# A change to a kernel

A Trainium2 kernel in raw Bass. Each change is traced through the code before it is run; then its result is given, and at the end why.

## The inputs

The reference program's inputs, by name, type and shape:

~~~text
x: float32 [32, 128, 512]
cond_1024: float32 [32, 512]
L0_cond_Wx: float32 [512, 2048]
L0_cond_Wh: float32 [512, 2048]
L0_cond_b: float32 [2048]
L1_cond_W_z: float32 [512, 512]
L1_cond_U_z: float32 [512, 512]
L1_cond_C_z: float32 [512, 512]
L1_cond_b_z: float32 [512]
L1_cond_W_r: float32 [512, 512]
L1_cond_U_r: float32 [512, 512]
L1_cond_C_r: float32 [512, 512]
L1_cond_b_r: float32 [512]
L1_cond_W: float32 [512, 512]
L1_cond_U: float32 [512, 512]
L1_cond_C: float32 [512, 512]
L1_cond_b: float32 [512]
~~~

## The kernel

This version passes the check below. Parts that the changes do not touch are left out, as marked.

~~~python
import concourse.bass as bass
from concourse import mybir
from contextlib import ExitStack
def lstm_then_gru(nc, x, cond, wx, wh, b0, w_z, u_z, c_z, b_z, w_r, u_r, c_r, b_r, w_h, u_h, c_h, b_h, out):
    f32 = mybir.dt.float32
    f16 = mybir.dt.float16
    bf16 = mybir.dt.bfloat16
    i32 = mybir.dt.int32
    ALU = mybir.AluOpType
    ACT = mybir.ActivationFunctionType
    AX = mybir.AxisListType
    B, T, D = x.shape
    P = 128
    K = D // P
    J = P // B
    GL, GG = 4, 3
    U = 8
    LAG = 1
    FL, F = 4, 8
    Q = 4
    NG = T // Q
    HI, LO = 0, 1
    PASSES = [(HI, HI), (HI, LO), (LO, HI)]
    FW = 28
    NL = 4
    SLAB = 2048
    assert T % U == 0 and J == K == 4 and U == 2 * Q and F == 2 * Q and FL == Q == NL and FW % Q == 0
    EXPONENT = 0x7F800000
    TOP = 14
    DOWN = 32
    LEAST = 2.0 ** (-2 * (16 + DOWN))
    HALF_BITS = float((129 + 2 * DOWN) << 22)
    def inverse_bits(n):
        return float((2 * 127 + n) << 23)
    def natural(a, t, count=Q):
        return a[:, t:t + count, :].rearrange("b t (k j p) -> j b (t k) p", k=K, j=J)
    with ExitStack() as ctx:
        def sbuf(name, shape, dt=f32):
            return ctx.enter_context(nc.sbuf_tensor(name, shape, dt))
        def psum(name, shape, dt=f32):
            return ctx.enter_context(nc.psum_tensor(name, shape, dt))
        def sem(name):
            return ctx.enter_context(nc.semaphore(name))
# ... lines 44 to 60 left out
        def a_x(r): return sc[:, r, 0:1]
        def a_h(r): return sc[:, r, 1:2]
        def r_l(r): return sc[:, r, 2:3]
        def a_y(r): return sc[:, r, 3:4]
        def a_g(r): return sc[:, r, 4:5]
        def r_g(r): return sc[:, r, 5:6]
        term0 = sbuf("term0", [P, GL, P])
        term1 = sbuf("term1", [P, GG * P])
        x_nat = sbuf("x_nat", [P, 2, Q * P])
        xT = sbuf("xT", [P, 2, Q * P])
        x2T = sbuf("x2T", [P, 2, 2, Q * P], f16)
# ... lines 72 to 103 left out
        h0_in = sem("h0_in")
        x_in = [sem(f"x_in{n}") for n in range(2)]
        wx_in = [sem(f"wx_in{k}") for k in range(K)]
        wh_in = [sem(f"wh_in{k}") for k in range(K)]
        w1_in = [sem(f"w1_in{g}") for g in range(GG)]
        u1_in = [sem(f"u1_in{g}") for g in range(GG)]
# ... lines 110 to 132 left out
        raw_x = sem("raw_x")
# ... lines 134 to 137 left out
        xT_done = sem("xT_done")
# ... lines 139 to 170 left out
        g_lo = sem("g_lo")
        oT_done = sem("oT_done")
        o_done = sem("o_done")
        y_nat_done = sem("y_nat_done")
        block = ctx.enter_context(nc.Block())
        T_WH, T_W_SQUARES, T_U_SQUARES, T_WU_SCALE = 1, 2, 3, 4
        HALVES = 2
        assert LAG == 1 and T_WU_SCALE + 5 == F + LAG
        def ticks(tick):
            for t in range(T + LAG):
                tick(t, t % U, t // U)
        def runs_lstm(t):
            return t < T
        def runs_gru(t):
            return t >= LAG
        def rows(j):
            return slice(B * j, B * j + B)
        def place(area, n):
            flat = area[:].rearrange("p a k n -> p (a k n)") if area is wh2 else area[:].rearrange("p a k g n -> p (a k g n)")
            return flat[:, 2 * SLAB * n:2 * SLAB * (n + 1)].bitcast(f32)
        def by_gate(value):
            return value.rearrange("p (k n) -> p k n", k=K)
        wx_raw = [place(wh2, k) for k in range(K)]
        wh_raw = [place(w12, 0), place(w12, 1), place(w12, 2), place(u12, 0)]
        w_raw = [stage[:, g, :] for g in range(GG)]
        u_raw = [stage[:, GG + g, :] for g in range(GG)]
        c_raw = [place(u12, 1), place(u12, 2), o_area[:].rearrange("p a r n -> p (a r n)")]
        l_squared = x2T[:].rearrange("p r a n -> p (r a n)")
        g_squared = o_nat.rearrange("p r n -> p (r n)").bitcast(f16)
        N2 = SLAB // 2
        wx_again = [stage[:, k, :] for k in range(K)]
        b11, b12 = stage[:, 0:2, 0:N2], stage[:, 0:2, N2:]
        b21, b22 = stage[:, 2:4, 0:N2], stage[:, 2:4, N2:]
        t1, t3, t4, t2 = b11, b12, b21, b22
        N_T1, N_T3, N_T2, N_T4 = range(4)
        def parts(slab):
            return stage[:, slab, :].bitcast(f16).rearrange("p (a k n) -> p a k n", a=2, k=2)
        t_parts = [parts(4), parts(5), parts(0), parts(1)]
        t_whole = [t1, t3, t2, t4]
        pre = stage[:, 2, :].rearrange("p (t n) -> p t n", t=NL)
        xs = stage[:, 3, 0:Q * P]
        xs2 = stage[:, 3, Q * P:3 * Q * P].bitcast(f16).rearrange("p (r a n) -> p r a n", r=2, a=2)
        def blocks(x_group):
            v = x_group.rearrange("p (m s h c) -> p m s h c", m=2, s=2, h=2)
            return [v[:, :, a, b, :] for a in range(2) for b in range(2)]
        def in_pairs(n):
            return xs[:, P * n:P * n + P].rearrange("p (m c) -> p m c", m=2)
        T_AGAIN, T_MADE = 9, 12
        QUARTERS = 4
        T_HIGH = {12: (0,), 13: (1,), 14: (2, 3), 15: (4, 5), 16: (6, 7), 18: (8, 9), 19: (10, 11), 20: (12, 13), 21: (14,), 22: (15,)}
        T_LOW = {13: (0,), 14: (1,), 15: (2,), 16: (3, 4), 17: (5, 6), 18: (7,), 19: (8,), 20: (9, 10), 21: (11, 12), 22: (13, 14), 23: (15,)}
        NG_W = FW // Q
        assert max(T_LOW) <= FW - 5
        def quarter(area, p):
            return area[:, p % QUARTERS // 2, N2 // 2 * (p % 2):N2 // 2 * (p % 2 + 1)]
        @block.sync
        def _(sp):
            def load(t, r):
                for j in range(J):
                    sp.dma_start(x_nat[rows(j), r, :].rearrange("b (n p) -> b n p", p=B), natural(x, t)[j]
                                 ).then_inc(x_in[r], 16)
            def load_gate(to, w, done):
                sp.dma_start(by_gate(to), w.rearrange("(k p) n -> p k n", p=P)).then_inc(done, 16)
            for j in range(J // 2):
                sp.dma_start(x_nat[rows(j), 0, :].rearrange("b (n p) -> b n p", p=B), natural(x, 0)[j]).then_inc(x_in[0], 16)
            for k in range(K):
                sp.dma_start(wx_raw[k], wx[P * k:P * k + P, :]).then_inc(wx_in[k], 16)
            for k in range(K):
                sp.dma_start(wh_raw[k], wh[P * k:P * k + P, :]).then_inc(wh_in[k], 16)
            load(Q, 1)
            for g, w in enumerate((w_z, w_r, w_h)):
                load_gate(w_raw[g], w, w1_in[g])
            for g, w in enumerate((c_z, c_r, c_h)):
                load_gate(c_raw[g], w, c1_in[g])
            for g, w in enumerate((u_z, u_r, u_h)):
                load_gate(u_raw[g], w, u1_in[g])
            def store(t, r, group):
                sp.wait_ge(o_done, group + 1)
                for j in range(J):
                    sp.dma_start(natural(out, t)[j], o_nat[rows(j), r, :].rearrange("b (n p) -> b n p", p=B)
                                 ).then_inc(out_done[r], 16)
            def tick(t, n, i):
                q, r = n % Q, n // Q
                group = 2 * i + r
                if q == 0 and (group + 2 < NG):
                    sp.wait_ge(xT_done, group + 1)
                    load(t + 2 * Q, r)
                if t == T_AGAIN:
                    sp.wait_ge(cand_ps, F - 1)
                    sp.wait_ge(w1_split, HALVES * GG)
                    sp.wait_ge(u1_split, HALVES * GG)
                    for k in range(K):
                        sp.dma_start(wx_again[k], wx[P * k:P * k + P, :]).then_inc(again_in, 16)
                if q == Q - 1 and group >= 1:
                    store(Q * (group - 1), 1 - r, group - 1)
            ticks(tick)
            r = (NG - 1) % 2
            for t, count, done in ((T - Q, Q - 1, NG), (T - 1, 1, NG + 1)):
                sp.wait_ge(o_done, done)
                c = P * (t % Q)
                for j in range(J):
                    sp.dma_start(natural(out, t, count)[j], o_nat[rows(j), r, c:c + P * count].rearrange("b (n p) -> b n p", p=B)
                                 ).then_inc(out_done[r], 16)
            for r in range(2):
                sp.wait_ge(out_done[r], 16 * J * (NG // 2 + 1 + r))
        @block.gpsimd
        def _(pool):
            for j in range(J):
                pool.dma_start(h_nat[rows(j), :].rearrange("b (k p) -> b k p", k=K), cond.rearrange("b (k j p) -> j b k p", k=K, j=J)[j]
                               ).then_inc(h0_in, 16)
            for j in range(J):
                pool.dma_start(term0[rows(j), :, :].rearrange("b g (k p) -> b (g k) p", k=K),
                               b0.rearrange("(o n j p) -> j o n p", o=1, n=GL * K, j=J)[j].to_broadcast([B, GL * K, B])
                               ).then_inc(bias0_in, 16)
            for g, b in enumerate((b_z, b_r, b_h)):
                for j in range(J):
                    pool.dma_start(term1[rows(j), P * g:P * g + P].rearrange("b (k p) -> b k p", k=K),
                                   b.rearrange("(o k j p) -> j o k p", o=1, k=K, j=J)[j].to_broadcast([B, K, B])
                                   ).then_inc(bias1_in, 16)
            for r in range(2):
                pool.sem_inc(out_done[r], 16 * J)
            def add_out(s, m, group):
                pool.wait_ge(gT_done, s + 1)
                r, q = m // Q, m % Q
                if q == 0 and (s >= 2 * Q):
                    pool.wait_ge(o_done, group - 1)
                nc.gpsimd.tensor_tensor(oT[:, r, q, :], yT[:, q, :], gT[:, m % 2, :], ALU.add).then_inc(oT_done, 1)
            def make_t(n, k):
                to, of, less = ((t1, b12, b11), (t3, b22, b12), (t2, b22, t1), (t4, b21, t2))[n]
                if 2 * n + k >= 2:
                    pool.wait_ge(t_made, 2 * n + k - 1)
                nc.gpsimd.tensor_tensor(to[:, k, :], of[:, k, :], less[:, k, :], ALU.subtract).then_inc(t_made, 1)
            def make_s(r, group):
                a11, a12, a21, a22 = blocks(xT[:, r, :])
                s1, s2, s3, s4 = (in_pairs(m) for m in range(4))
                before = 4 * (group - NG_W)
                pool.wait_ge(xT_done, group + 1)
                if group > NG_W:
                    pool.wait_ge(xs_lo, group - NG_W)
                else:
                    pool.wait_ge(t_split, 4 * QUARTERS)
                nc.gpsimd.tensor_tensor(s1, a21, a22, ALU.add).then_inc(xs_done, 1)
                nc.gpsimd.tensor_tensor(s3, a11, a21, ALU.subtract).then_inc(xs_done, 1)
                pool.wait_ge(xs_done, before + 1)
                nc.gpsimd.tensor_tensor(s2, s1, a11, ALU.subtract).then_inc(xs_done, 1)
                pool.wait_ge(xs_done, before + 3)
                nc.gpsimd.tensor_tensor(s4, a12, s2, ALU.subtract).then_inc(xs_done, 1)
            def tick(t, n, i):
                q, r = n % Q, n // Q
                group = 2 * i + r
                if T_MADE <= t < T_MADE + 8:
                    if t == T_MADE:
                        pool.wait_ge(again_in, 16 * K)
                    pool.wait_ge(g_done, t - LAG + 1)
                    make_t((t - T_MADE) // 2, t % 2)
                if t > LAG:
                    m = (n - LAG - 1) % U
                    add_out(t - LAG - 1, m, (t - LAG - 1) // Q)
                if runs_lstm(t):
                    pool.wait_ge(hT_done, t + 1)
                    if q == 0:
                        pool.wait_ge(xT_done, group + 1)
                    if Q <= t < F + Q:
                        pool.wait_ge(zr_ps, t - Q + 1)
                        pool.wait_ge(oT_done, t - Q + 1)
                    nc.gpsimd.tensor_tensor(yT[:, q, :], xT[:, r, P * q:P * q + P], hT[:, n % 2, :], ALU.add
                                            ).then_inc(yT_done, 1)
                if F <= t < T:
                    pool.wait_ge(yT_done, t + 1)
                    pool.wait_ge(scg_done, group + 1)
                    nc.gpsimd.tensor_scalar(y_scaled[:, n % 2, :], yT[:, q, :], a_y(r), None, ALU.mult
                                            ).then_inc(y_scaled_done, 1)
                    pool.wait_ge(y_hi, t + 1 - F)
                    nc.gpsimd.tensor_tensor(y2T[:, q, LO, :], y_scaled[:, n % 2, :], y2T[:, q, HI, :], ALU.subtract
                                            ).then_inc(y_lo, 1)
                if q == Q - 1 and NG_W <= group + 2 < NG:
                    make_s(r, group + 2)
                if t == T - 1:
                    pool.wait_ge(h_done, T)
                    nc.gpsimd.tensor_tensor(y_nat[:], x_nat[:, r, P * q:P * q + P], h_nat[:], ALU.add).then_inc(y_nat_done, 1)
            ticks(tick)
        @block.scalar
        def _(act):
            for j in range(J // 2, J):
                act.dma_start(x_nat[rows(j), 0, :].rearrange("b (n p) -> b n p", p=B), natural(x, 0)[j]).then_inc(x_in[0], 16)
            act.wait_ge(zeroed, 1)
            nc.scalar.activation(col["dummy"], col["dummy"], ACT.Sigmoid).then_inc(table_up, 1)
            def total(squared, value, n, done):
                nc.scalar.activation(squared, value, ACT.Square, scale=2.0 ** -DOWN, accum_out=sums[:, n:n + 1]).then_inc(done, 1)
            def hi_part(w2, value, scale, done):
                nc.scalar.mul(w2, value, scale).then_inc(done, 1)
            def wx_squared(k):
                act.wait_ge(wx_in[k], 16)
                if k > 0:
                    act.wait_ge(wx_squares, k)
                total(l_squared, wx_raw[k], k, wx_squares)
            def wh_squared(k):
                act.wait_ge(wh_in[k], 16)
                if k == 0:
                    act.wait_ge(wx_squares, K)
                else:
                    act.wait_ge(wh_squares, k)
                total(l_squared, wh_raw[k], K + k, wh_squares)
            def wx_high(k):
                hi_part(wx2[:, HI, k, :], wx_raw[k], col["a_wx"], wx_hi)
            def wh_high(k):
                hi_part(wh2[:, HI, k, :], wh_raw[k], col["a_wh"], wh_hi)
            def w_squared(g):
                act.wait_ge(w1_in[g], 16)
                if g == 0:
                    act.wait_ge(cond_ps, 1)
                else:
                    act.wait_ge(w1_squares, g)
                total(g_squared, w_raw[g], 2 * K + g, w1_squares)
            def u_squared(g):
                act.wait_ge(u1_in[g], 16)
                if g == 0:
                    act.wait_ge(w1_squares, GG)
                else:
                    act.wait_ge(u1_squares, g)
                total(g_squared, u_raw[g], 2 * K + GG + g, u1_squares)
            def w_high(g):
                hi_part(w12[:, HI, :, g, :], by_gate(w_raw[g]), col["a_w"], w1_hi)
            def u_high(g):
                hi_part(u12[:, HI, :, g, :], by_gate(u_raw[g]), col["a_u"], u1_hi)
            def t_high(p):
                n = p // QUARTERS
                act.wait_ge(t_made, 2 * n + 1 + p % QUARTERS // 2)
                if n == N_T2:
                    act.wait_ge(t_split, QUARTERS + QUARTERS // 2)
                if n == N_T4:
                    act.wait_ge(t_split, 2 * QUARTERS)
                hi_part(quarter(t_parts[n][:, HI], p), quarter(t_whole[n], p), col["a_wx"], t_hi)
            for k in range(K):
                wx_squared(k)
            wh_squared(0)
            act.wait_ge(wx_scale, 1)
            wx_high(1)
            wx_high(2)
            wh_squared(1)
            def after_state(t):
                if t == 0:
                    wh_squared(2)
                    wh_squared(3)
                if t == T_WH:
                    wx_high(3)
                    act.wait_ge(wh_scale, 1)
                    act.wait_ge(gates_ps, 2)
                    act.wait_ge(wx_split, 2)
                    wh_high(0)
                    wh_high(1)
                    wh_high(2)
                if t == T_W_SQUARES:
                    w_squared(0)
                if t == T_U_SQUARES:
                    u_squared(0)
                if t == T_WU_SCALE + 1:
                    w_high(2)
                if t == T_WU_SCALE + 2:
                    u_high(2)
            def after_cand(t):
                if t == T_WH:
                    wh_high(3)
                if t == T_W_SQUARES:
                    w_squared(1)
                    w_squared(2)
                if t == T_U_SQUARES:
                    u_squared(1)
                    u_squared(2)
                if t == T_WU_SCALE:
                    act.wait_ge(w1_scale, 1)
                    act.wait_ge(gates_ps, FL)
                    act.wait_ge(wh_split, HALVES * K)
                    w_high(0)
                    w_high(1)
                if t == T_WU_SCALE + 1:
                    act.wait_ge(u1_scale, 1)
                    u_high(0)
                    u_high(1)
            def tick(t, n, i):
                s, q, r = t - LAG, n % Q, n // Q
                group = 2 * i + r
                if runs_lstm(t):
                    act.wait_ge(tg_sum, t + 1)
                    nc.scalar.activation(tg_cell[:, 0:P], gates[:, 3 * P:4 * P], ACT.Tanh)
                    act.wait_ge(ifo_sum, t + 1)
                    nc.scalar.activation(ifo, ifo, ACT.Sigmoid).then_inc(ifo_done, 1)
                    act.wait_ge(cell_done, t + 2)
                    nc.scalar.activation(tanh_c[:], cell, ACT.Tanh).then_inc(tanh_c_done, 1)
                if t > T_MADE and t in T_HIGH:
                    t_high(T_HIGH[t][0])
                if t == T_WH:
                    after_state(t)
                if runs_gru(t):
                    act.wait_ge(zr_sum, s + 1)
                    nc.scalar.activation(zr[:], zr[:], ACT.Sigmoid).then_inc(zr_done, 1)
                if FL - 1 <= t < T - 1:
                    act.wait_ge(hT_done, t + 1)
                    if (n + 1) % Q == 0:
                        act.wait_ge(scl_done, group + 2)
                    nc.scalar.mul(h2T[:, HI, :], hT[:, n % 2, :], a_h((n + 1) % U // Q)).then_inc(h_hi, 1)
                if F <= t < T:
                    act.wait_ge(y_scaled_done, t + 1 - F)
                    if t >= F + Q:
                        act.wait_ge(zr_ps, t - Q + 1)
                    nc.scalar.copy(y2T[:, q, HI, :], y_scaled[:, n % 2, :]).then_inc(y_hi, 1)
                if (q == 1 and 0 < group < NG_W - 1) or t == 2:
                    act.wait_ge(xT_done, group + 2)
                    act.wait_ge(scl_done, group + 2)
                    if t >= 2 * Q:
                        act.wait_ge(gates_ps, t - 1)
                    nc.scalar.mul(x2T[:, 1 - r, HI, :], xT[:, 1 - r, :], a_x(1 - r)).then_inc(x_hi, 1)
                if t == T_MADE:
                    t_high(T_HIGH[t][0])
                elif len(T_HIGH.get(t, ())) > 1:
                    t_high(T_HIGH[t][1])
                if t != T_WH:
                    after_state(t)
                if runs_gru(t):
# ... lines 490 to 506 left out
        def _(dve):
# ... lines 508 to 515 left out
            def link(instruction):
                links[0] += 1
                instruction.then_inc(link_done, 1)
                dve.wait_ge(link_done, links[0])
            def inverse(to, of, n):
                return nc.vector.tensor_scalar(to.bitcast(i32), of.bitcast(i32), -1.0, inverse_bits(n), ALU.mult, ALU.add)
            def power(to, of):
                return nc.vector.tensor_scalar(to.bitcast(i32), of.bitcast(i32), EXPONENT, None, ALU.bitwise_and)
            def weight_scale(n, first, count, name, done):
                dve.wait_ge(squares_ps, min(n + 1, 3))
                to = powers[:, n:n + 1]
                link(nc.vector.tensor_reduce(to, ps_squares[:, first:first + count], AX.X, ALU.add))
                link(nc.vector.tensor_scalar(to, to, LEAST, None, ALU.max))
                link(power(to, to))
                link(nc.vector.tensor_scalar(to.bitcast(i32), to.bitcast(i32), 0.5, HALF_BITS, ALU.mult, ALU.add))
                link(power(to, to))
                inverse(col[name], to, TOP).then_inc(done, 1)
                dve.wait_ge(done, 1)
            def common(n, w):
                link(nc.vector.tensor_tensor(col["larger"], powers[:, n:n + 1], powers[:, n + 1:n + 2], ALU.max))
                link(inverse(col["inv_larger"], col["larger"], 0))
                nc.vector.tensor_scalar(undo[:, w:w + 1], col["larger"], 2.0 ** (-2 * TOP), None, ALU.mult)
                link(nc.vector.tensor_scalar(factors[:, n:n + 2], powers[:, n:n + 2], col["inv_larger"], None, ALU.mult))
            def hi_part(hi, value, scale):
                return nc.vector.tensor_scalar(hi, value, scale, None, ALU.mult)
            def lo_part(lo, value, scale, hi):
                return nc.vector.scalar_tensor_tensor(lo, value, scale, hi, ALU.mult, ALU.subtract)
            def undone(to, ps, scale, term):
                return nc.vector.scalar_tensor_tensor(to, ps, scale, term, ALU.mult, ALU.add)
            def lstm_scales(r, group):
                dve.wait_ge(bound_ps, group)
                t0, t1, a = (base[:, r, c:c + 1] for c in range(3))
                if group < NG_W:
                    nc.vector.tensor_scalar(t0, ps_bound[:, r:r + 1], 1.0, None, ALU.add).then_inc(base_done, 1)
                else:
                    nc.vector.tensor_scalar(t0, ps_bound[:, r:r + 1], 1.0, 4.0, ALU.add, ALU.mult).then_inc(base_done, 1)
                dve.wait_ge(base_done, 3 * group - 2)
                power(t1, t0).then_inc(base_done, 1)
                dve.wait_ge(base_done, 3 * group - 1)
                inverse(a, t1, TOP).then_inc(base_done, 1)
                dve.wait_ge(base_done, 3 * group)
                nc.vector.tensor_scalar(sc[:, r, 0:2], factors[:, 0:2], a, None, ALU.mult)
                nc.vector.tensor_scalar(sc[:, r, 2:3], undo[:, 0:1], t1, None, ALU.mult).then_inc(scl_done, 1)
            def gru_scales(r, group):
                nc.vector.tensor_scalar(sc[:, r, 3:5], factors[:, 2:4], base[:, r, 2:3], None, ALU.mult)
                nc.vector.tensor_scalar(r_g(r), undo[:, 1:2], base[:, r, 1:2], None, ALU.mult).then_inc(scg_done, 1)
            def largest(r):
                nc.vector.tensor_reduce(raw[:, r:r + 1], x_nat[:, r, :], AX.X, ALU.max, apply_absolute_value=True
                                        ).then_inc(raw_x, 1)
            def turn(r):
                nc.vector.transpose(xT[:, r, :], x_nat[:, r, :]).then_inc(xT_done, 1)
            dve.wait_ge(x_in[0], 16 * J)
            turn(0)
            dve.wait_ge(h0_in, 16 * J)
            nc.vector.transpose(h0T[:], h_nat[:]).then_inc(h0T_done, 1)
            def wx_low(k):
                lo_part(wx2[:, LO, k, :], wx_raw[k], col["a_wx"], wx2[:, HI, k, :]).then_inc(wx_split, 1)
            def wh_low(k, half):
                dve.wait_ge(wh_hi, k + 1)
                c = slice(SLAB // HALVES * half, SLAB // HALVES * (half + 1))
                lo_part(wh2[:, LO, k, c], wh_raw[k][:, c], col["a_wh"], wh2[:, HI, k, c]).then_inc(wh_split, 1)
            def w_low(g, half):
                dve.wait_ge(w1_hi, g + 1)
                k = slice(K // HALVES * half, K // HALVES * (half + 1))
                lo_part(w12[:, LO, k, g, :], by_gate(w_raw[g])[:, k], col["a_w"], w12[:, HI, k, g, :]).then_inc(w1_split, 1)
            def u_low(g, half):
                dve.wait_ge(u1_hi, g + 1)
                k = slice(K // HALVES * half, K // HALVES * (half + 1))
                lo_part(u12[:, LO, k, g, :], by_gate(u_raw[g])[:, k], col["a_u"], u12[:, HI, k, g, :]).then_inc(u1_split, 1)
            def t_low(p):
                n = p // QUARTERS
                dve.wait_ge(t_hi, p + 1)
                lo_part(quarter(t_parts[n][:, LO], p), quarter(t_whole[n], p), col["a_wx"], quarter(t_parts[n][:, HI], p)
                        ).then_inc(t_split, 1)
            weight_scale(0, 0, K, "a_wx", wx_scale)
            link(hi_part(wx2[:, HI, 0, :], wx_raw[0], col["a_wx"]))
            wx_low(0)
            dve.wait_ge(wx_hi, 1)
            wx_low(1)
            dve.wait_ge(bias0_in, 16 * J)
            def after_sums(t):
                if t == T_WH:
                    weight_scale(1, K, K, "a_wh", wh_scale)
            def after_state(t):
                if t == 0:
                    dve.wait_ge(wx_hi, 2)
                    wx_low(2)
                    dve.wait_ge(x_in[1], 16 * J)
                    largest(1)
                if t == T_WH:
                    common(0, 0)
                    turn(1)
                    lstm_scales(1, 1)
                    dve.wait_ge(wx_hi, 3)
                    wx_low(3)
                    wh_low(0, 0)
                    wh_low(0, 1)
                    wh_low(1, 0)
                    dve.wait_ge(bias1_in, 16 * GG * J)
                    dve.wait_ge(cond_ps, 1)
                    link(nc.vector.tensor_tensor(term1[:], ps_c[:, 0:GG * P], term1[:], ALU.add))
            def after_cell(t):
                if t == T_WU_SCALE + 2:
                    w_low(1, 1)
                if t == T_WU_SCALE + 3:
                    u_low(0, 0)
                if t == T_WU_SCALE + 4:
                    u_low(1, 1)
                    u_low(2, 0)
                if t in T_LOW:
                    t_low(T_LOW[t][-1])
            def after_keep(t):
                if t == T_WH + 1:
                    wh_low(2, 1)
                if t == T_WU_SCALE:
                    weight_scale(2, 2 * K, GG, "a_w", w1_scale)
                if t == T_WU_SCALE + 1:
                    w_low(0, 0)
                if t == T_WU_SCALE + 2:
                    w_low(2, 0)
                if t == T_WU_SCALE + 3:
                    u_low(0, 1)
                if t == T_WU_SCALE + 4:
                    u_low(2, 1)
            def after_cand(t):
                if t == T_WH:
                    wh_low(1, 1)
                    wh_low(2, 0)
                if t == T_WH + 1:
                    wh_low(3, 0)
                    wh_low(3, 1)
                if t == T_WU_SCALE:
                    weight_scale(3, 2 * K + GG, GG, "a_u", u1_scale)
                    common(2, 1)
                if t == T_WU_SCALE + 1:
                    w_low(0, 1)
                    w_low(1, 0)
                if t == T_WU_SCALE + 2:
                    w_low(2, 1)
                if t == T_WU_SCALE + 3:
                    u_low(1, 0)
            H1, H2 = slice(0, 2 * P), slice(2 * P, 4 * P)
            def bias0(half):
                return term0[:].rearrange("p g c -> p (g c)")[:, half]
            def evict(n, u, to, ps, term):
                dve.wait_ge(seven_ps, 2 * (u - FW) + n)
                undone(to, ps, r_l(u // Q % 2), term).then_inc(evicted, 1)
            def first_out(u):
                evict(1, u, pre[:, u % NL, H1], ps_l[(u + 1) % NL][:, H2], bias0(H1))
            def fifth_out(u):
                evict(2, u, pre[:, (u + 1) % NL, H2], ps_fifth[:, H1], bias0(H2))
            def sixth_out(u):
                dve.wait_ge(evicted, 2 * (u - FW) + 2)
                evict(3, u, pre[:, u % NL, H2], ps_l[(u + 1) % NL][:, H2], pre[:, (u + 1) % NL, H2])
            def seventh_out(u):
                evict(4, u, pre[:, (u + 1) % NL, H1], ps_l[(u + 1) % NL][:, H2], bias0(H1))
            def new_state(t, n):
                dve.wait_ge(tanh_c_done, t + 1)
                nc.vector.tensor_tensor(h_nat[:], gates[:, 2 * P:3 * P], tanh_c[:], ALU.mult).then_inc(h_done, 1)
                dve.wait_ge(h_done, t + 1)
                if t >= 2:
                    dve.wait_ge(yT_done, t - 1)
                nc.vector.transpose(hT[:, n % 2, :], h_nat[:]).then_inc(hT_done, 1)
            def turn_out(r, group, count=Q):
                dve.wait_ge(oT_done, Q * group + count)
                nc.vector.transpose(o_nat[:, r, 0:P * count], oT[:, r, 0:count].rearrange("p t c -> p (t c)")).then_inc(o_done, 1)
            def tick(t, n, i):
                s, q, r = t - LAG, n % Q, n // Q
                group = 2 * i + r
                m = (n - LAG) % U
                r_s = m // Q
# ... lines 687 to 700 left out
                if q == 0 and NG_W <= group + 1 < NG:
                    lstm_scales(1 - r, group + 1)
                if q == 1 and NG_W <= group + 1 < NG:
                    dve.wait_ge(x_hi, group + 1)
                    lo_part(x2T[:, 1 - r, LO, :], xT[:, 1 - r, :], a_x(1 - r), x2T[:, 1 - r, HI, :]).then_inc(x_lo, 1)
                if q == 2 and NG_W <= group + 2 < NG:
                    dve.wait_ge(x_in[r], 16 * J * (i + 2))
                    largest(r)
                if q == 3 and group >= 1 and t < T:
                    dve.wait_ge(out_done[1 - r], 16 * J * ((group - 1) // 2 + 1))
# ... lines 711 to 718 left out
                after_cell(t)
                if t == T_WH:
                    new_state(t, n)
                    after_state(t)
# ... lines 723 to 725 left out
                if gru:
# ... lines 727 to 729 left out
                    undone(zr[:], ps_g[s % 2][:, 0:2 * P], r_g(r_s), term1[:, 0:2 * P]).then_inc(zr_sum, 1)
                if lstm and t != T_WH:
                    new_state(t, n)
                if gru:
# ... lines 734 to 746 left out
                if FL - 1 <= t < T - 1:
# ... lines 748 to 750 left out
                    lo_part(h2T[:, LO, :], hT[:, n % 2, :], a_h(r_h), h2T[:, HI, :]).then_inc(h_lo, 1)
                if t != T_WH:
                    after_state(t)
                if gru:
# ... lines 755 to 757 left out
                if q == 0 and 0 < group < NG_W - 1:
                    if t >= Q:
                        dve.wait_ge(yT_done, t)
                    turn(1 - r)
                    lstm_scales(1 - r, group + 1)
                if q == 3 and NG_W <= group + 2 < NG:
                    dve.wait_ge(yT_done, t + 1)
# ... lines 765 to 775 left out
                if q == 3 and group + 2 < NG_W:
                    dve.wait_ge(x_in[r], 16 * J * (i + 2))
                    largest(r)
                if gru:
                    if s > 0:
# ... lines 781 to 808 left out
        def _(pe):
            by_pass = [(a, b, k) for a, b in PASSES for k in range(K)]
            def product(bank, c0, c1, moving, still, first, last, opens, closes, steps=by_pass):
                for a, b, k in steps[first:last]:
                    for j in range(J):
                        mm = nc.tensor.matmul(bank[B * j:B * j + B, c0:c1].rearrange("p (n c) -> p n c", c=B),
                                              still(a, k), moving(b, k, j),
                                              start=opens and (a, b, k) == steps[0],
                                              stop=closes and (a, b, k) == steps[-1], skip_group_check=True)
                return mm
            def as_given(bank, c0, still, weights, chunk, opens, closes):
                for j in range(J):
                    mm = nc.tensor.matmul(bank[rows(j), c0:c0 + weights.shape[1] // J].rearrange("p (n c) -> p n c", c=B),
                                          still[:, B * chunk:B * chunk + B],
                                          weights.rearrange("p (n j c) -> p j n c", j=J, c=B)[:, j],
                                          start=opens, stop=closes, skip_group_check=True)
                return mm
            def wx_of(b, k, j):
                return wx2[:, b, k, :].rearrange("p (n j c) -> p j n c", j=J, c=B)[:, j]
            def wh_of(b, k, j):
                return wh2[:, b, k, :].rearrange("p (n j c) -> p j n c", j=J, c=B)[:, j]
            def w_of(b, k, j):
                return w12[:, b, k, :, :].rearrange("p g (n j c) -> p j (g n) c", j=J, c=B)[:, j]
            def u_of(g0, g1):
                return lambda b, k, j: u12[:, b, k, g0:g1, :].rearrange("p g (n j c) -> p j (g n) c", j=J, c=B)[:, j]
            def x_of(r, q):
                return lambda a, k: x2T[:, r, a, P * q + B * k:P * q + B * k + B]
            def y_of(q):
                return lambda a, k: y2T[:, q, a, B * k:B * k + B]
            def state_of(s2T):
                return lambda a, k: s2T[:, a, B * k:B * k + B]
            HALF, WAIT = 6, 8
            END = len(by_pass)
            def bound(r, group):
                pe.wait_ge(raw_x, group)
                for j in range(J):
                    mm = nc.tensor.matmul(ps_bound[rows(j), r:r + 1], ones16[:], raw[:, r:r + 1], start=True, stop=True)
                mm.then_inc(bound_ps, 1)
            def squares(first, count):
                nc.tensor.matmul(ps_squares[:, first:first + count], ones[:], sums[:, first:first + count],
                                 start=True, stop=True).then_inc(squares_ps, 1)
            def gate_as_given(bank, g, still, raw_weights, chunks, opens, closes):
                for k in chunks:
                    mm = as_given(bank, P * g, still, by_gate(raw_weights)[:, k, :], k, opens and (g, k) == (0, 0), closes and k == K - 1)
                return mm
            FOURTH = 3
            halves = [(a, b, k) for a, b in PASSES for k in range(K // 2)]
            def seventh(bank, half, operand, weights, opens, first=0, last=len(halves)):
                for a, b, k in halves[first:last]:
                    for j in range(J):
                        mm = nc.tensor.matmul(bank[rows(j), 2 * P * half:2 * P * half + 2 * P].rearrange("p (n c) -> p n c", c=B),
                                              operand(a, k),
                                              weights(b, k).rearrange("p (n j c) -> p j n c", j=J, c=B)[:, j],
                                              start=opens and (a, b, k) == halves[0], stop=(a, b, k) == halves[-1],
                                              skip_group_check=True)
                return mm
            def a_of(r, q, half):
                return lambda a, k: x2T[:, r, a, P * q + B * (2 * half + k):P * q + B * (2 * half + k) + B]
            def s_of(r, n, m):
                c = P * (n - 1) + P // 2 * m
                return lambda a, k: xs2[:, r, a, c + B * k:c + B * k + B]
            def b_of(half, columns):
                return lambda b, k: wx2[:, b, 2 * half + k, N2 * columns:N2 * columns + N2]
            def t_of(n):
                return lambda b, k: t_parts[n][:, b, k, :]
            pe.wait_ge(zeroed, 3)
            pe.wait_ge(xT_done, 1)
            for k in range(K):
                pe.wait_ge(wx_in[k], 16)
                for t in range(FL - 1):
                    as_given(ps_l[t], 0, xT[:, 0, P * t:P * t + P], wx_raw[k], k, k == 0, False)
            pe.wait_ge(wx_squares, K)
            squares(0, K)
            def go_on(count):
                product(ps_l[0], 0, GL * P, wx_of, x_of((NG - 1) % 2, Q - 1), 0, count, True, False)
            def tick(t, n, i):
                s, q, r = t - LAG, n % Q, n // Q
                group = 2 * i + r
                lstm, gru = runs_lstm(t), runs_gru(t)
                if lstm and t < FL:
                    pe.wait_ge(hT_done if t > 0 else h0T_done, max(t, 1))
                    state = hT[:, (t - 1) % 2, :] if t > 0 else h0T[:]
                    for k in range(K):
                        if t == 0:
                            pe.wait_ge(wh_in[k], 16)
                        done = as_given(ps_l[t], 0, state, wh_raw[k], k, False, k == K - 1)
                    done.then_inc(gates_ps, 1)
                    if t == 0:
                        for k in range(K):
                            as_given(ps_l[FL - 1], 0, xT[:, 0, P * (FL - 1):P * FL], wx_raw[k], k, k == 0, False)
                elif lstm:
                    if t == FL:
                        pe.wait_ge(wh_split, HALVES * K)
                    if t >= FW and q % 2 == 1:
                        pe.wait_ge(evicted, 2 * (t - FW) + 2)
                    pe.wait_ge(h_hi, t + 1 - FL)
                    product(ps_l[t % NL], 0, GL * P, wh_of, state_of(h2T), 0, WAIT, False, False)
                    pe.wait_ge(h_lo, t + 1 - FL)
                    product(ps_l[t % NL], 0, GL * P, wh_of, state_of(h2T), WAIT, END, False, True).then_inc(gates_ps, 1)
                if t == T_WH:
                    pe.wait_ge(wh_squares, K)
                    squares(K, K)
                    bound(1, 1)
                m = t - 1
                if 0 <= m < T and m >= 2:
                    pe.wait_ge(cand_sum, m - 1)
                if 0 <= m < F:
                    pe.wait_ge(yT_done, m + 1)
                    for g in range(GG):
                        if m == 0:
                            pe.wait_ge(w1_in[g], 16)
                        gate_as_given(ps_g[m % 2], g, yT[:, m % Q, :], w_raw[g], (0, 1), True, False)
                elif F <= m < T:
                    if m == F:
                        pe.wait_ge(w1_split, HALVES * GG)
                    pe.wait_ge(y_hi, m + 1 - F)
                    product(ps_g[m % 2], 0, GG * P, w_of, y_of(m % Q), 0, HALF, True, False)
                if 0 <= m < F:
                    for g in range(GG):
                        done = gate_as_given(ps_g[m % 2], g, yT[:, m % Q, :], w_raw[g], (2, 3), False, m == 0)
                    if m == 0:
                        done.then_inc(zr_ps, 1)
                elif F <= m < T:
                    pe.wait_ge(y_lo, m + 1 - F)
                    product(ps_g[m % 2], 0, GG * P, w_of, y_of(m % Q), HALF, END, False, False)
                if t == 1:
                    pe.wait_ge(wh_scale, 1)
                    for g in range(GG):
                        pe.wait_ge(c1_in[g], 16)
                        done = gate_as_given(ps_c, g, h0T, c_raw[g], range(K), True, True)
                    done.then_inc(cond_ps, 1)
                if t == T:
                    go_on(3)
                recurs = gru and s > 0
                if recurs and s < F:
                    pe.wait_ge(gT_done, s)
                    for g in (0, 1):
                        if s == 1:
                            pe.wait_ge(u1_in[g], 16)
                        done = gate_as_given(ps_g[s % 2], g, gT[:, (s - 1) % 2, :], u_raw[g], range(K), False, g == 1)
                    done.then_inc(zr_ps, 1)
                elif recurs:
                    if s == F:
                        pe.wait_ge(u1_split, HALVES * (GG - 1))
                    pe.wait_ge(g_hi, s - F + 1)
                    product(ps_g[s % 2], 0, 2 * P, u_of(0, 2), state_of(g2T), 0, WAIT, False, False)
                    pe.wait_ge(g_lo, s - F + 1)
                    product(ps_g[s % 2], 0, 2 * P, u_of(0, 2), state_of(g2T), WAIT, END, False, True).then_inc(zr_ps, 1)
                if FL - 1 <= t < FW - 1:
                    if t == FL - 1:
                        pe.wait_ge(wx_split, K)
                    pe.wait_ge(ifo_sum, t + 2 - NL)
                    if q == Q - 1:
                        pe.wait_ge(x_lo, group + 1)
                    product(ps_l[(t + 1) % NL], 0, GL * P, wx_of, x_of((n + 1) % U // Q, (n + 1) % Q), 0, END, True, False)
                if t == T_WU_SCALE:
                    pe.wait_ge(w1_squares, GG)
                    pe.wait_ge(u1_squares, GG)
                    squares(2 * K, 2 * GG)
                if q % 2 == 0:
                    if FW <= t < T:
                        pe.wait_ge(evicted, 2 * (t - FW) + 3)
                        seventh(ps_l[(t + 1) % NL], 1, s_of(r, 3, q // 2), t_of(N_T3), False).then_inc(seven_ps, 1)
                    if FW <= t + 2 < T:
                        u, v = t + 2, t + 3
                        ru, qu = u // Q % 2, u % Q
                        if qu == 0:
                            pe.wait_ge(xs_lo, u // Q - NG_W + 1)
                        seventh(ps_l[v % NL], 0, a_of(ru, qu + 1, 1), t_of(N_T4), False, FOURTH)
                        seventh(ps_l[v % NL], 1, a_of(ru, qu, 0), b_of(0, 0), False).then_inc(seven_ps, 1)
                        if u > FW:
                            pe.wait_ge(evicted, 2 * (u - FW) - 2)
# ... lines 981 to 1019 left out
_INS = ['x', 'cond_1024', 'L0_cond_Wx', 'L0_cond_Wh', 'L0_cond_b',
# ... lines 1021 to 1023 left out
def kernel(**inputs):
# ... lines 1025 to 1030 left out
    for name in _INS:
        a = _np.ascontiguousarray(inputs[name])
        arrays[f"in_{name}_dram"] = a
        args.append(nc.dram_tensor(f"in_{name}_dram", a.shape, _mybir.dt.from_np(a.dtype), kind="ExternalInput").ap())
    shape = inputs['x'].shape
    out = nc.dram_tensor("out_0_dram", shape, _mybir.dt.float32, kind="ExternalOutput").ap()
# ... lines 1037 to 1040 left out
~~~

## The check

Each version is built for the chip and then run in the instruction-level simulator with its race detector on. The run must end, and the outputs must be finite and agree with the reference within bounds. A version can fail by a data race, a semaphore race, a deadlock, NaN or inf, wrong values, a read of memory that it has not written, or a refusal by the build. The simulator fills memory that was never written with NaN and refuses most reads of bytes that still belong to an earlier tile.

## Change 1, to the kernel above

~~~diff
--- before.py
+++ after.py
@@ -237,7 +237,6 @@
                 sp.dma_start(wx_raw[k], wx[P * k:P * k + P, :]).then_inc(wx_in[k], 16)
             for k in range(K):
                 sp.dma_start(wh_raw[k], wh[P * k:P * k + P, :]).then_inc(wh_in[k], 16)
-            load(Q, 1)
             for g, w in enumerate((w_z, w_r, w_h)):
                 load_gate(w_raw[g], w, w1_in[g])
             for g, w in enumerate((c_z, c_r, c_h)):
@@ -278,6 +277,7 @@
             for j in range(J):
                 pool.dma_start(h_nat[rows(j), :].rearrange("b (k p) -> b k p", k=K), cond.rearrange("b (k j p) -> j b k p", k=K, j=J)[j]
                                ).then_inc(h0_in, 16)
+            pool.wait_ge(wh_in[0], 16)
             for j in range(J):
                 pool.dma_start(term0[rows(j), :, :].rearrange("b g (k p) -> b (g k) p", k=K),
                                b0.rearrange("(o n j p) -> j o n p", o=1, n=GL * K, j=J)[j].to_broadcast([B, GL * K, B])
@@ -410,6 +410,8 @@
             wh_squared(1)
             def after_state(t):
                 if t == 0:
+                    for j in range(J):
+                        act.dma_start(x_nat[rows(j), 1, :].rearrange("b (n p) -> b n p", p=B), natural(x, Q)[j]).then_inc(x_in[1], 16)
                     wh_squared(2)
                     wh_squared(3)
                 if t == T_WH:
@@ -600,12 +602,11 @@
                 if t == 0:
                     dve.wait_ge(wx_hi, 2)
                     wx_low(2)
-                    dve.wait_ge(x_in[1], 16 * J)
-                    largest(1)
                 if t == T_WH:
                     common(0, 0)
+                    dve.wait_ge(x_in[1], 16 * J)
                     turn(1)
-                    lstm_scales(1, 1)
+                    largest(1)
                     dve.wait_ge(wx_hi, 3)
                     wx_low(3)
                     wh_low(0, 0)
@@ -614,6 +615,8 @@
                     dve.wait_ge(bias1_in, 16 * GG * J)
                     dve.wait_ge(cond_ps, 1)
                     link(nc.vector.tensor_tensor(term1[:], ps_c[:, 0:GG * P], term1[:], ALU.add))
+                if t == T_WH + 1:
+                    lstm_scales(1, 1)
             def after_cell(t):
                 if t == T_WU_SCALE + 2:
                     w_low(1, 1)
@@ -908,6 +911,7 @@
                 if t == T_WH:
                     pe.wait_ge(wh_squares, K)
                     squares(K, K)
+                if t == T_WH + 1:
                     bound(1, 1)
                 m = t - 1
                 if 0 <= m < T and m >= 2:
~~~

### Trace

1. Hunks, in order.
   - SP: `load(Q, 1)` is gone (x_nat row 1, x_in[1]).
   - Pool: a wait on wh_in[0] before the term0 loads.
   - ACT `after_state(0)`: four DMAs into x_nat row 1, each adding 16 to x_in[1].
   - DVE t=0: the x_in[1] wait and `largest(1)` leave.
   - DVE t=1: the wait, `turn(1)`, then `largest(1)`, with `lstm_scales(1, 1)` gone.
   - DVE t=2: `lstm_scales(1, 1)`.
   - PE: `bound(1, 1)` goes from t=1 to t=2 (ps_bound, raw, bound_ps).

2. Is the moved load the same transfer? `natural(x, Q)[j]` with `x_nat[rows(j), 1, :]` equals the body of `load(Q, 1)`. Four DMAs give x_in[1] = 64, which is what `dve.wait_ge(x_in[1], 16 * J)` asks. ACT may issue a plain fp32 DMA, as its row 0 loads do. These are the first writes of row 1, so no earlier reader is endangered.

3. Can the Pool wait block? wh_in[0] gets 16 from an SP DMA with no SP wait ahead of it. Its source is DRAM, and nothing Pool does later feeds it. term0 and term1 arrive later; `bias0_in` and `bias1_in` still guard DVE. This closes.

4. Does the new chain cycle?
   - PE at t=2 first waits hT_done 2, which DVE gives in `new_state` at t=1, before `after_state(1)`. Then `bound` waits raw_x 1, from `largest(1)` at DVE t=1.
   - DVE `lstm_scales(1, 1)` at t=2 waits bound_ps 1. It sits after `new_state(2)`.
   - ACT at t=2 waits xT_done 2 and scl_done 2 only after its tanh_c and zr work of that tick. DVE can therefore reach its `after_state(2)`, as far as the printed lines show. Lines 734 to 746 and the group 1 x_lo are left out. The extra scl_done count is in unseen code and unaltered.

5. Does ps_bound meet another engine in its bank? The allocation is left out. DVE reads squares 1 in `weight_scale(1, ...)` before `largest(1)`, so the bound write follows that read. The term1 add reads ps_c after `largest(1)`, so PE's bound at t=2 is unordered with it. That matters only if ps_c and ps_bound share a bank, which no printed line shows. Squares at t=4 follow h_hi ≥ 1. ACT raises h_hi only after hT_done 4, which DVE gives after `lstm_scales(1, 1)`. No finding rests here.

6. Are the scales ready for their readers? `lstm_scales(1, 1)` needs factors and undo, written by `common(0, 0)` at t=1. It writes sc row 1 and raises scl_done. ACT reads a_x(1) at t=2 and a_h(1) at t=3 behind scl_done 2. The next call, group 2 at t=4, uses row 0 and expects base_done 3·2−2 = 4 after its own first increment, on top of 3 from group 1. The counts agree.

7. Who overwrites x_nat row 1, and what holds it back from the moved reader? SP's tick has:
   `if q == 0 and (group + 2 < NG): sp.wait_ge(xT_done, group + 1); load(t + 2 * Q, r)`.
   - t=0: group 0, xT_done ≥ 1, load(8, 0) into row 0. Only `turn(0)` reads row 0 by then, so this is safe.
   - t=4: group 1, xT_done ≥ 2, load(12, 1) into row 1.
   - Between them, t=1 to 3 give SP nothing: the store needs group ≥ 1 and q = 3, first at t=7, and T_AGAIN is t=9. xT_done ≥ 2 is thus the only gate before load(12, 1).

8. xT_done reaches 2 when `turn(1)` completes. DVE now runs `turn(1)` first and `largest(1)` after it, and `largest` reads `x_nat[:, r, :]`. Its increment goes to raw_x, which SP never waits on. Could an earlier SP wait cover it? None mentions raw_x, bound_ps or scl_done. On the old order `largest(1)` preceded `turn(1)` on DVE, whose queue the Trainium skill calls strict FIFO; the load could start only after both.

9. Does a middle trip share this? At q=3, t=3, `largest(0)` runs, and `turn(0)` follows at t=4; `load` at t=8 waits xT_done 3. There the maximum still comes before the turn. Only group 1 is reversed. The last loads use that same pattern.

10. In the failing interleaving, `turn(1)` ends, xT_done = 2, and SP, already parked at t=4, issues four DMAs into x_nat row 1 while DVE starts `largest(1)` on those bytes. The DMA's start-up latency may keep the value right, yet latency is no ordering. The x_in[1] increments of this load do follow DVE's wait for 64, so the semaphore itself is clean.

11. Weighing: the deadlock and bank suspicions find no support in the printed lines. The write-after-read pair on x_nat row 1 has no edge on any schedule. Forecast: the race detector reports a data race between SP's load(12, 1) and `largest(1)`.

Verdict before the run: it fails with a data race (chance of passing: 5 in 100).

### Result

The version failed with a data race.

~~~text
RaceCondition: Single-core race (core 0)
WRITE(x_nat) without proper synchronization with prior op READ(x_nat) which is DVE instruction #43, but this WRITE is only synchronized with DVE instructions through #42. The current op is SDMA packets on HWDGE queue of SP (qSPDynamicHW) engines 0,1,2,3,4,5,6,7,8,9,10,11,12,13,14,15 (#23 on engine 0).
Prior Instruction I-4358 : DVE TensorReduce out=[dt.bfloat16@raw_set+1:[[2, 128], [1, 1]]] in=[dt.float32@x_nat_set+512:[[1024, 128], [1, 512]]] op=AluOpType.max axis=AxisListType.X apply_absolute_value=True  update:S[raw_x]++1
Current Instruction I-77 :  SP DMACopy wait:S[xT_done]>=2 out=[dt.float32@x_nat_set+512:[[1024, 32], [32, 16], [1, 32]]] in=[dt.float32@in_x_dram_set+6144:[[65536, 32], [128, 16], [1, 32]]] queue=qSPDynamicHW mode=Copy oob_is_err=True cce_op=AluOpType.bypass single_packet=False ant_dge_precooked=True  update:S[x_in1]+=16
~~~

## Trying a fix

Steps 7, 8 and 10 already found this. The write is SP's I-77, `load(12, 1)`, released by `xT_done>=2`; the read is DVE instruction #43, `largest(1)`, while that semaphore covers DVE only through #42, `turn(1)`. The turn must again increment last.

~~~diff
--- before.py
+++ after.py
@@ -606,6 +606,6 @@
                     common(0, 0)
                     dve.wait_ge(x_in[1], 16 * J)
+                    largest(1)
                     turn(1)
-                    largest(1)
                     dve.wait_ge(wx_hi, 3)
                     wx_low(3)
~~~

With `largest(1)` ahead of `turn(1)` in DVE's in-order queue, `xT_done` 2 covers both reads of x_nat row 1, as at group 0. Both stay behind the wait for x_in[1] at 64, and no count changes. `raw_x` rises earlier, which shortens PE's wait. The remaining risks are left-out lines: a bank shared by ps_c and ps_bound, and where DVE first waits for group 1's x_hi. Neither shows in the message. Chance of passing: 85 in 100.

The patched version passed the check.

The run confirms that issuing `largest(1)` before `turn(1)` removes the race, which cures the fault; the patched version was not run on a chip. The moved loads, the Pool wait and the delayed bound passed together, none tested alone. Given up is only `turn(1)` ahead of the reduction. An SP wait on raw_x before the refill, added to the wait on xT_done, should also serve (not run). In the forecast "as at group 0" is false: there `turn(0)` is the one printed reader. "shortens PE's wait" was not timed.

## Why change 1 failed

The deciding rule, from the code and the message: of this in-order engine's own work, a semaphore raised by a compute instruction orders only that instruction and the compute before it, so a reader issued afterwards is not covered by it. Before the change `largest(1)` stood at t=0 and `turn(1)` at t=1, so the turn's increment covered both. A chip has no edge there either. The DMA could change x under the reduction and so alter the scale (not run).

The trace in hindsight. The forecast of the trace was right. Steps 7 and 8 decided it, and both hold.

Step 9's claim that "The last loads use that same pattern" rests on left-out lines: `largest(r)` at q=2 is printed, but the turn for those groups is not. Step 5 left the bank of ps_bound open, since the allocation is not printed.

The patched version passed with the new ACT loads, the Pool wait and the delayed bound and scales. That settles the doubts of steps 4 and 5 for the simulator only.

To carry over. When two readers of a buffer are swapped on one engine and the refill waits on the semaphore of only one of them, check that this reader is still the last one issued, or that another wait ahead of the refill covers the reader issued after it.
